# A change to a kernel

A Trainium2 kernel in Tile. Each change is traced through the code before it is run; then its result is given, and at the end why.

## The inputs

From the reference program:

~~~python
kernel_name = 'mk_seq_preln_d2_jaxref_r8_53b847'
~~~

The reference program's inputs, by name, type and shape:

~~~text
L0_attn_x: float32 [4, 1024, 128]
L0_attn_W_kv: float32 [128, 32]
L0_attn_g_kv: float32 [32]
L0_attn_W_kdec: float32 [32, 128]
L0_attn_W_vdec: float32 [32, 128]
L0_attn_W_q: float32 [128, 64]
L0_attn_W_qdec: float32 [64, 128]
L0_attn_W_krope: float32 [128, 512]
L0_attn_W_qrope: float32 [64, 512]
L0_attn_W_o: float32 [128, 128]
L0_ffn_router_w: float32 [128, 8]
L0_ffn_router_b: float32 [8]
L0_ffn_w1: float32 [8, 128, 1024]
L0_ffn_w2: float32 [8, 512, 128]
L1_attn_Wqkv: float32 [384, 128]
L1_attn_bqkv: float32 [384]
L1_attn_Wout: float32 [128, 128]
L1_attn_bout: float32 [128]
L1_attn_Wgate: float32 [128, 128]
L1_attn_bgate: float32 [128]
L1_attn_pos_bias: float32 [38, 16]
L1_ffn_ln_gamma: float32 [128]
L1_ffn_ln_beta: float32 [128]
L1_ffn_abel_w: float32 [128, 128]
L1_ffn_abel_b: float32 [128]
L1_ffn_moe_gate_w: float32 [128, 8]
L1_ffn_moe_gate_b: float32 [8]
L1_ffn_ew1: float32 [8, 128, 256]
L1_ffn_eb1: float32 [8, 256]
L1_ffn_ew2: float32 [8, 256, 128]
L1_ffn_eb2: float32 [8, 128]
L1_ffn_gens: float32 [3, 128, 128]
L1_ffn_gc_w: float32 [256, 1]
L1_ffn_gc_b: float32 [1]
~~~

## The kernel

This version passes the check below. Parts that the changes do not touch are left out, as marked.

~~~python
import itertools
from contextlib import ExitStack
import numpy as np
import concourse.bass as bass
import concourse.tile as tile
from concourse import bass_isa, mybir
from concourse.masks import make_identity
from concourse._compat import with_exitstack
F32 = mybir.dt.float32
BF16 = mybir.dt.bfloat16
I32 = mybir.dt.int32
AF = mybir.ActivationFunctionType
ALU = mybir.AluOpType
AX = mybir.AxisListType
PSUM = bass.MemoryType.PSUM
P = 128
B, T, D = 4, 1024, 128
NB = T // P
NT = B * NB
H = 16
NPAIR = H // 2
ROPE, HD = 32, 8
DQK = ROPE + HD
KVR, QR = 32, 64
LAT = QR + KVR
SLOT = 64
VSLOT = 32
VW = HD + 1
VCOLS = H * VW + VSLOT - VW
ATT_SCALE = 1.0 / float(np.sqrt(np.float32(DQK)))
NEG = -1e30
E, FFN = 8, 512
NFC = FFN // P
SORTED = ((0, NT - NB), (NT - NB, NT))
OFFSETS = list(range(0, 33))
FAR = [48, 64, 96, 128, 192]
NFAR, REACH = len(FAR), FAR[-1]
NO = len(OFFSETS)
MAXO = OFFSETS[-1]
WIN = MAXO + P
DIST = P - 1 + WIN
HSLOT = 32
VW = HD + 1
VCOLS = H * VW + VSLOT - VW
L1_SCALE = float(HD) ** -0.5
FF1 = 256
NROT = 3
EXPM_TERMS = 12
EXPM_STEPS = 20
LN_EPS = 1e-5
RMS_EPS = 1e-6
# ... lines 52 to 83 left out
def fused_layers(ctx: ExitStack, tc: tile.TileContext, a: dict, out: bass.AP):
    nc = tc.nc
    ctx.enter_context(nc.allow_non_contiguous_dma(reason="small per-partition vectors"))
    const = ctx.enter_context(tc.tile_pool(name="const", bufs=1))
    small = ctx.enter_context(tc.tile_pool(name="small", bufs=3))
    def load(name, shape, src, eng=None):
        t = const.tile(shape, F32, tag=name, name=name)
        (eng or nc.sync).dma_start(out=t, in_=src)
        return t
    def row_bcast(name, src, n):
        return load(name, [P, n], src.partition_broadcast(P), nc.gpsimd)
    gens = load("gens", [P, NROT, P], a["L1_ffn_gens"].rearrange("n p d -> p n d"))
    pow2 = row_bcast("pow2", a["c_pow2"][0], EXPM_STEPS)
    x = const.tile([P, NT, D], F32, tag="x", name="x")
    def load_x(b):
        nc.sync.dma_start(
            out=x[:, b * NB : (b + 1) * NB, :],
            in_=a["L0_attn_x"][b].rearrange("(i p) d -> p i d", p=P),
        )
    load_x(0)
    w_lat = const.tile([P, LAT], F32, tag="w_lat", name="w_lat")
    nc.scalar.dma_start(out=w_lat[:, :QR], in_=a["L0_attn_W_q"])
    nc.scalar.dma_start(out=w_lat[:, QR:], in_=a["L0_attn_W_kv"])
    g_lat = const.tile([LAT, 1], F32, tag="g_lat", name="g_lat")
# ... lines 108 to 110 left out
    w_dec = const.tile([LAT, 3 * H * HD], F32, tag="w_dec", name="w_dec")
# ... lines 112 to 115 left out
    w_qrope = const.tile([LAT, H * ROPE], F32, tag="w_qrope", name="w_qrope")
# ... lines 117 to 139 left out
    ident = const.tile([P, P], F32, tag="ident", name="ident")
    make_identity(nc, ident)
    ln_eps = const.tile([P, 1], F32, tag="ln_eps", name="ln_eps")
    nc.gpsimd.memset(ln_eps, LN_EPS)
    rms_eps = const.tile([P, 1], F32, tag="rms_eps", name="rms_eps")
    nc.gpsimd.memset(rms_eps, RMS_EPS)
    def layer_norm(src):
        stats = small.tile([P, NB, 6], F32, tag="ln_stats")
        mv = small.tile([P, NB, 2], F32, tag="ln_mv")
        for i in range(NB):
            nc.vector.bn_stats(stats[:, i, :], src[:, i, :])
        for i in range(NB):
            nc.vector.bn_aggr(mv[:, i, :], stats[:, i, :])
        rstd = small.tile([P, NB], F32, tag="ln_rstd")
        nc.scalar.activation(rstd, mv[:, :, 1], AF.Sqrt, bias=ln_eps)
        nc.vector.reciprocal(rstd, rstd)
        return mv, rstd
    def normalize(dst, src, mv, rstd, i):
        nc.vector.tensor_scalar(
            dst, src, mv[:, i, 0:1], rstd[:, i : i + 1], ALU.subtract, ALU.mult
        )
    def first_max(oh, l, eq):
        mx = small.tile([P, NB], F32, tag="fm_mx")
# ... lines 163 to 168 left out
        rank = small.tile([P, NB], F32, tag="fm_rank")
# ... lines 170 to 174 left out
    rot = const.tile([P, P], F32, tag="rot", name="rot")
    class Room:
        def __init__(self, *rooms):
            self.rooms = [[r, 0] for r in rooms]
# ... lines 179 to 193 left out
    mp = const.tile([P, NT], F32, tag="mp", name="mp")
    routed = []
    def route(t0, t1, room, ps_1, slack=1):
# ... lines 197 to 200 left out
        src_i = const.tile([P, nblk], I32, tag=f"src_i{t0}", name=f"src_i{t0}")
        ex_i = const.tile([P, nblk], I32, tag=f"ex_i{t0}", name=f"ex_i{t0}")
        pos_i = const.tile([P, nt], I32, tag=f"pos_i{t0}", name=f"pos_i{t0}")
# ... lines 204 to 222 left out
        for b in range(t0 // NB, t1 // NB):
# ... lines 224 to 228 left out
            for g in range(NB // 4):
# ... lines 230 to 238 left out
                ps = ps_1.tile([P, 512], F32, tag="ps1")
# ... lines 240 to 250 left out
                ps = ps_1.tile([P, 512], F32, tag="ps1")
# ... lines 252 to 272 left out
        ps = ps_1.tile([P, 512], F32, tag="ps1")
# ... lines 274 to 280 left out
        before = room([P, E])
# ... lines 282 to 349 left out
        ps = ps_1.tile([P, 512], F32, tag="ps1")
# ... lines 351 to 364 left out
    keep = ph0.enter_context(tc.tile_pool(name="keep", bufs=1))
    with ExitStack() as ph:
        pc = ph.enter_context(tc.tile_pool(name="a_c", bufs=1))
        pk = ph.enter_context(tc.tile_pool(name="a_k", bufs=2))
        pw = ph.enter_context(tc.tile_pool(name="a_w", bufs=2))
        ps_v = ph.enter_context(tc.tile_pool(name="a_ps_v", bufs=1, space=PSUM))
        ps_1 = ph.enter_context(tc.tile_pool(name="a_ps_1", bufs=7, space=PSUM))
        ph.enter_context(tc.manual_schedule(engines={mybir.EngineType.PE}))
        cmask = pc.tile([P, 512], F32, tag="cmask")
# ... lines 374 to 378 left out
        def rotate(nat, ps, i):
# ... lines 380 to 385 left out
            t2 = pw.tile([P, H, ROPE], F32, tag="rope2", bufs=1)
# ... lines 387 to 395 left out
        def heads_T(dst, nat, g, copy):
            ps = ps_1.tile([P, 512], F32, tag="ps1")
            for q in range(4):
                pr = g * 4 + q
                nc.tensor.transpose(
                    ps[:, q * P : (q + 1) * P],
                    nat[:, 2 * pr : 2 * pr + 2, :].rearrange("p h s -> p (h s)"),
                    ident,
                )
            copy(dst[:, g * 4 : g * 4 + 4, :], ps.rearrange("p (q t) -> p q t", t=P))
        norms = {}
        def latents(n):
# ... lines 408 to 410 left out
            for q in range(4):
                xn = pw.tile([P, D], F32, tag="xn_nat", bufs=4)
# ... lines 413 to 415 left out
            xnT = pw.tile([P, 512], F32, tag="xnT", bufs=1)
            ps = ps_1.tile([P, 512], F32, tag="ps1")
# ... lines 418 to 421 left out
            ps = ps_1.tile([P, 512], F32, tag="ps1")
# ... lines 423 to 427 left out
            lat = pw.tile([P, 4, LAT], F32, tag="lat", bufs=1)
            nc.vector.tensor_copy(lat, ps[:, : 4 * LAT].rearrange("p (q r) -> p q r", r=LAT))
            kvc = lat[:, :, QR:]
            sq = pw.tile([P, 4, KVR], F32, tag="sq", bufs=1)
            nc.vector.tensor_tensor(sq, kvc, kvc, ALU.mult)
            rms = small.tile([P, 4], F32, tag="rms")
# ... lines 434 to 440 left out
            ps = ps_1.tile([P, 512], F32, tag="ps1")
            for q in range(4):
                nc.tensor.transpose(ps[:LAT, q * P : (q + 1) * P], lat[:, q, :], ident)
            cT = pw.tile([LAT, 512], F32, tag="cT", bufs=1)
# ... lines 445 to 448 left out
        def operands():
# ... lines 450 to 454 left out
            for n in range(B * T // 512):
                b, c = divmod(n, 2)
                if c == 0:
                    kT = (keep, pk)[b % 2].tile([P, NPAIR, T], F32, tag="kT", bufs=1, name="kT")
                    va = pk.tile([P, NB, VCOLS], F32, tag="va")
                    nc.gpsimd.memset(va, 1.0)
                    vah = va[:, :, : H * VW].rearrange("p i (h d) -> p i h d", d=VW)
                qT = (pk if n % 3 else keep).tile(
# ... lines 463 to 466 left out
                for q in range(4):
# ... lines 468 to 474 left out
                    kn = pw.tile([P, H, SLOT], F32, tag="kn", bufs=1)
                    nc.gpsimd.memset(kn[:, :, DQK:], 1.0)
                    psk = ps_1.tile([P, 512], F32, tag="ps1")
# ... lines 478 to 480 left out
                    qn = pw.tile([P, H, SLOT], F32, tag="qn", bufs=1)
                    nc.gpsimd.memset(qn[:, :, DQK:], 0.0)
                    psc = ps_1.tile([P, 512], F32, tag="ps1")
# ... lines 484 to 489 left out
                    psq = ps_1.tile([P, 512], F32, tag="ps1")
# ... lines 491 to 511 left out
        def maxima(b, c, kT, va, qT):
            mxs = small.tile([P, 4, 2, H], F32, tag="mxs", bufs=2)
            def turn(m):
                ps = ps_1.tile([P, 512], F32, tag="ps1")
                for q in range(4):
                    nc.tensor.transpose(ps[:H, q * P : (q + 1) * P], m[:, q, :], ident)
                mT = small.tile([H, 512], F32, tag="mT", bufs=2)
                nc.scalar.copy(mT, ps[:H])
                for hh in range(2):
                    r = hh * SLOT + DQK
                    nc.sync.dma_start(
                        out=qT[r : r + 1, :, :], in_=mT[hh * NPAIR : (hh + 1) * NPAIR, :]
                    )
            def over():
                m = small.tile([P, 4, H], F32, tag="m", bufs=2)
                if c == 0:
                    nc.vector.tensor_scalar(m, mxs[:, :, 0, :], -1.0, None, ALU.mult)
                else:
                    nc.vector.tensor_reduce(
                        m, mxs.rearrange("p q k h -> p q h k"), AX.X, ALU.max, negate=True
                    )
                later(2, lambda: turn(m))
            for q in range(4):
                wide = (c * 4 + q + 1) * P
                for pr in range(NPAIR):
                    for k0 in range(0, wide, 512):
# ... lines 538 to 540 left out
                        for hh in range(2):
                            r0 = hh * SLOT
                            sc = ps_1.tile([P, 512], F32, tag="ps1")
# ... lines 544 to 563 left out
        def blocks_of(c):
            last = c * 4 + 3
            order = [kb for pair in zip(range(0, last), range(last, 0, -1)) for kb in pair]
            return list(dict.fromkeys(order))
        def attend(b, c, kT, va, qT):
            on = pw.tile([P, 4, D], F32, tag="on", bufs=1)
            def normalized(avs, g):
                ps = ps_1.tile([P, 512], F32, tag="ps1")
# ... lines 572 to 576 left out
                rden = small.tile([P, 4, 4], F32, tag="rden")
# ... lines 578 to 588 left out
            def turned():
                ps = ps_1.tile([P, 512], F32, tag="ps1")
                for q in range(4):
                    nc.tensor.transpose(ps[:, q * P : (q + 1) * P], on[:, q, :], ident)
                onT = pw.tile([P, 512], F32, tag="avs")
                nc.scalar.copy(onT, ps)
                later(1, lambda: projected(onT))
            def projected(onT):
                ps = ps_1.tile([P, 512], F32, tag="ps1")
                for q in range(4):
                    nc.tensor.matmul(
                        ps[:, q * D : (q + 1) * D], onT[:, q * P : (q + 1) * P], w_o,
                        start=True, stop=True,
                    )
                i0 = b * NB + c * 4
                xc = x[:, i0 : i0 + 4, :]
                nc.vector.tensor_tensor(
                    xc, xc, ps.rearrange("p (q d) -> p q d", d=D), ALU.add
                )
            order = blocks_of(c)
            for g in range(4):
                av = ps_v.tile([P, 512], F32, tag="av")
                for kb in order:
# ... lines 612 to 614 left out
                    def values(g=g, kb=kb, q0=q0, pts=pts, av=av):
                        for hl in range(4):
                            h = 4 * g + hl
                            nc.tensor.matmul(
                                av[hl * VSLOT : (hl + 1) * VSLOT, q0:],
                                va[:, kb, h * VW : h * VW + VSLOT],
                                pts[hl // 2][:, hl % 2, q0:],
                                start=(kb == order[0]), stop=(kb == order[-1]),
                                skip_group_check=True,
                            )
                        if kb == order[-1]:
                            avs = pw.tile([P, 512], F32, tag="avs")
                            nc.vector.tensor_copy(avs, av)
                            later(1, lambda: normalized(avs, g))
                    for pr in (2 * g, 2 * g + 1):
                        sts = []
                        for hh in range(2):
                            r0 = hh * SLOT
                            st = ps_1.tile([P, 512], F32, tag="ps1")
# ... lines 634 to 640 left out
                        pt = pw.tile([P, 2, 512], F32, tag="pt", bufs=4)
# ... lines 642 to 655 left out
        def later(steps, do):
            due.append([steps, do])
        def pass_step():
            for item in list(due):
                item[0] -= 1
                if item[0] <= 0:
                    due.remove(item)
                    item[1]()
        def exponential():
            mat = [P, NROT, P]
            def three():
                st = ps_1.tile([P, 512], F32, tag="ps1", name="ps1")
                return st[:, : NROT * P].rearrange("p (n d) -> p n d", d=P)
            norm = small.tile([P, NROT], F32, tag="x_norm", bufs=1)
            nc.vector.tensor_reduce(norm, gens, AX.X, ALU.add, apply_absolute_value=True)
            nc.gpsimd.partition_all_reduce(norm, norm, P, bass_isa.ReduceOp.max)
            over = small.tile([P, NROT, EXPM_STEPS], F32, tag="x_over", bufs=1)
            for n in range(NROT):
                nc.vector.tensor_scalar(over[:, n, :], pow2, norm[:, n : n + 1], None, ALU.is_lt)
            over_i = small.tile([P, NROT, EXPM_STEPS], I32, tag="x_over_i", bufs=1)
            nc.vector.tensor_copy(over_i, over)
            nc.vector.tensor_scalar(over, over, -0.5, 1.0, ALU.mult, ALU.add)
            scale = small.tile([P, NROT], F32, tag="x_scale", bufs=1)
            nc.vector.tensor_reduce(scale, over, AX.X, ALU.mult)
            am, at, R, RT = [
                pw.tile([P, 2, 512], F32, tag="pt", bufs=4, name="pt")[:, 0, : NROT * P]
# ... lines 682 to 725 left out
        making = operands()
        taking = (None for n in range(halves) for _ in maxima(*ready[n]))
        made = taken = 0
        def make(upto):
            nonlocal made
            while made < min(int(upto + 1e-6), halves * chunks):
                next(making)
                made += 1
        def take(upto):
            nonlocal taken
            while taken < min(int(upto + 1e-6), B * sum(items)):
                next(taking)
                taken += 1
        exping = exponential()
        first = 3 + chunks
        for k in range(first + items[0]):
            if k < first:
                make(k + 1)
            else:
                take(k + 1 - first)
                make(first + (k + 1 - first) * chunks // items[0])
                pass_step()
            if k % 2 == 0 or k > first + items[0] - 4:
                next(exping, None)
        for _ in exping:
            pass
        while due:
            pass_step()
        AHEAD = 0.7
        waiting = lambda: None
        w1 = w2 = None
        routing = iter(())
        def start_routing():
            rooms = (
                pk.tile([P, NPAIR, 512], F32, tag="qT", bufs=2, name="qT"),
                pw.tile([P, H, SLOT], F32, tag="kn", bufs=1, name="kn"),
                pk.tile([P, NB, VCOLS], F32, tag="va", name="va"),
            )
            return route(
                *SORTED[0], Room(*[r.rearrange("p i j -> p (i j)") for r in rooms]), ps_1
            )
        for n in range(halves):
            c = n % 2
            t0, m0 = taken, made
            def goals(p):
                if c == 0:
                    t1 = (n // 2 + 1) * sum(items)
                    return t0 + (t1 - t0) * min(1.0, p / 0.75), m0 + chunks * min(1.0, p / 0.95)
                now, ahead = min(1.0, p / 0.46), max(0.0, (p - 0.46) / 0.54)
                return (
                    t0 + items[0] * now + AHEAD * items[1] * ahead,
                    m0 + chunks * min(1.0, p / 0.38),
                )
# ... lines 779 to 782 left out
            for k, w in enumerate(weights):
                done += w
                t, m = goals(done / span)
                take((taken + t) / 2)
                following = next(steps)
                take(t)
                waiting()
                make(m)
                next(routing, None)
                pass_step()
                waiting = following
                if k == 1 and n == halves - 2:
                    routing = start_routing()
                    w1 = keep.tile([P, E, 2 * FFN], F32, tag="kT", name="w1")
                    for e in range(E):
                        nc.sync.dma_start(out=w1[:, e, :], in_=a["L0_ffn_w1"][e])
                if k == 1 and n == halves - 1:
                    w2 = keep.tile([P, E, NFC * D], F32, tag="qT", name="w2")
# ... lines 801 to 806 left out
        for _ in routing:
# ... lines 808 to 810 left out
    late = ctx.enter_context(
        tc.tile_pool(name="late", bufs=1, side="right", reuse_waits="tile")
    )
    ew1 = late.tile([P, E, FF1], F32, tag="ew1")
    ew2 = late.tile([P, E, FF1 // P, D], F32, tag="ew2")
    lw = ctx.enter_context(tc.tile_pool(name="late_w", bufs=1, side="right", reuse_waits="tile"))
    first_xnT = lw.tile([P, T], F32, tag="f_xnT")
    ph1 = ctx.enter_context(ExitStack())
    oc = ph1.enter_context(tc.tile_pool(name="o_c", bufs=1, side="right", reuse_waits="tile"))
    with ph0 as ph:
        one = ph.enter_context(tc.tile_pool(name="f_1", bufs=1, reuse_waits="tile"))
        pw = ph.enter_context(tc.tile_pool(name="f_p", bufs=2, reuse_waits="tile"))
        ps_h = ph.enter_context(tc.tile_pool(name="f_ps_h", bufs=2, space=PSUM, reuse_waits="tile"))
        ps_t = ph.enter_context(tc.tile_pool(name="f_ps_t", bufs=1, space=PSUM, reuse_waits="tile"))
        ps_1 = ph.enter_context(tc.tile_pool(name="f_ps_1", bufs=2, space=PSUM, reuse_waits="tile"))
        ps_y = ph.enter_context(tc.tile_pool(name="f_ps_y", bufs=1, space=PSUM, reuse_waits="tile"))
        ph.enter_context(tc.manual_schedule(
            engines={mybir.EngineType.PE, mybir.EngineType.DVE, mybir.EngineType.Pool}
        ))
        def of_group(j):
            g = int(j >= routed[0][0])
            return routed[g], j - g * routed[0][0]
        xgs, xgTs = {}, {}
        def fetch(j):
            (_, src_i, _, xn_d, _, _), k = of_group(j)
            xgs[j] = pw.tile([P, D], F32, tag="xg", bufs=6, name="xg")
            nc.gpsimd.indirect_dma_start(
                out=xgs[j][:, :], out_offset=None, in_=xn_d[:, :],
                in_offset=bass.IndirectOffsetOnAxis(ap=src_i[:, k : k + 1], axis=0),
            )
        def turn(j):
            ps = ps_1.tile([P, 512], F32, tag="ps1")
            nc.tensor.transpose(ps[:, :P], xgs.pop(j), ident)
            xgTs[j] = pw.tile([P, P], F32, tag="xgT", bufs=3, name="xgT")
            nc.vector.tensor_copy(xgTs[j], ps[:, :P])
        def front(j):
# ... lines 847 to 849 left out
            pa = ps_h.tile([P, 512], F32, tag="pa")
# ... lines 851 to 854 left out
            sa = pw.tile([P, 512], F32, tag="sa", bufs=3)
            nc.scalar.activation(sa, pa, AF.Silu)
            pg = ps_h.tile([P, 512], F32, tag="pg")
# ... lines 858 to 861 left out
            hw = pw.tile([P, 512], F32, tag="hw", bufs=3)
            nc.vector.tensor_tensor(hw, sa, pg, ALU.mult)
            return hw, e
        def back(j, hw, e):
            (_, _, _, _, y_d, _), k = of_group(j)
            ps = ps_t.tile([P, 512], F32, tag="ps2")
# ... lines 868 to 871 left out
            hT = pw.tile([P, 512], F32, tag="hT", bufs=3)
            nc.scalar.copy(hT, ps)
            yield
            y = ps_y.tile([P, 512], F32, tag="y")
# ... lines 876 to 881 left out
            ys = pw.tile([P, D], F32, tag="ys", bufs=4)
# ... lines 883 to 886 left out
        def tables():
            nonlocal w_qk, b_qk, even, b_qkv, by_far, by_query, by_key
            pos_n = one.tile([NO + 1, H], F32, tag="pos_n")
            nc.gpsimd.memset(pos_n, NEG)
            nc.sync.dma_start(out=pos_n[:NO], in_=a["L1_attn_pos_bias"][:NO])
            pick = one.tile([NO + 1, DIST], F32, tag="pick")
# ... lines 893 to 895 left out
            ps = ps_1.tile([P, 512], F32, tag="ps1")
            nc.tensor.matmul(ps[:H, :DIST], pos_n, pick, start=True, stop=True)
            bias = one.tile([H, DIST], F32, tag="bias")
            nc.vector.tensor_copy(bias, ps[:H, :DIST])
            rev = one.tile([H, DIST], F32, tag="rev")
# ... lines 901 to 905 left out
            w_qk = oc.tile([P, 2, H, HSLOT], F32, tag="w_qk")
# ... lines 907 to 911 left out
            b_qk = oc.tile([P, 3, 4], F32, tag="b_qk")
            nc.gpsimd.memset(b_qk, 0.0)
            bq = a["L1_attn_bqkv"][: 2 * D].rearrange("(j g l d) -> j l d g", j=2, l=4, d=HD)
            for j in range(3):
                for hl in range(4)[slice(0, 4) if j == 0 else slice(j - 1, 4, 2)]:
                    nc.sync.dma_start(
                        out=b_qk[hl * HSLOT : hl * HSLOT + HD, j, :], in_=bq[min(j, 1), hl]
                    )
            nc.vector.tensor_scalar(b_qk[:, 0, :], b_qk[:, 0, :], L1_SCALE, None, ALU.mult)
            ninth = oc.tile([P, 2], F32, tag="ninth")
# ... lines 922 to 925 left out
            even = oc.tile([P, 2], F32, tag="even")
            nc.sync.dma_start(out=even, in_=a["c_even"])
            b_qkv = oc.tile([P, 3 * D], F32, tag="b_qkv")
            nc.gpsimd.dma_start(out=b_qkv, in_=a["L1_attn_bqkv"].partition_broadcast(P))
            nc.vector.tensor_scalar(b_qkv[:, :D], b_qkv[:, :D], L1_SCALE, None, ALU.mult)
            far_n = one.tile([P, NFAR, H], F32, tag="far_n")
# ... lines 932 to 935 left out
            far_m = one.tile([P, NB * NFAR], F32, tag="far_m")
            nc.sync.dma_start(out=far_m, in_=a["c_far"])
            by_far = oc.tile([P, NB, NFAR, H], F32, tag="by_far")
# ... lines 939 to 945 left out
            by_query = oc.tile([P, H, WIN], F32, tag="by_query")
            by_key = oc.tile([P, H, WIN], F32, tag="by_key")
# ... lines 948 to 964 left out
        def statistics():
            first_norm.extend(layer_norm(x[:, :NB, :]))
            yield
# ... lines 968 to 988 left out
        room = one.tile([P, 3584], F32, tag="room")
        aside = [route(*SORTED[1], Room(room), ps_1, slack=2), tables()]
        def piece():
            while aside:
                try:
                    next(aside[0])
                    return
                except StopIteration:
                    aside.pop(0)
# ... lines 998 to 1004 left out
        for j in range(total + 2):
            if j + ahead == first:
                while len(routed) < 2:
                    piece()
            if j + ahead < total:
# ... lines 1010 to 1015 left out
            if j - 1 in backs:
                next(backs[j - 1])
            piece()
            if j - 2 in backs:
                next(backs.pop(j - 2))
            if j - 2 == first:
                for b in range(B - 2):
                    aside.append(outputs(b, pw.tile([P, NB, D], F32, tag="yg", name="yg")))
# ... lines 1024 to 1027 left out
    def prepare(b, ps_1, xnT, xl, xn_of, wT_of, narrow):
        rows = iter(range(6))
        def row():
            return narrow[:, next(rows)]
        xb = x[:, b * NB : (b + 1) * NB, :]
        def stats_of(src):
            stats = small.tile([P, NB, 6], F32, tag="ln_stats")
            mv = small.tile([P, NB, 2], F32, tag="ln_mv")
# ... lines 1036 to 1041 left out
            rstd = small.tile([P, NB], F32, tag="ln_rstd")
# ... lines 1043 to 1046 left out
        def normalized(dst, src, mv, rstd, i):
            eng = (nc.vector, nc.gpsimd)[i % 2]
            eng.tensor_scalar(
                dst, src, mv[:, i, 0:1], rstd[:, i : i + 1], ALU.subtract, ALU.mult
            )
# ... lines 1052 to 1057 left out
        for g in range(NB // 4):
# ... lines 1059 to 1062 left out
            ps = ps_1.tile([P, 512], F32, tag="ps1")
# ... lines 1064 to 1069 left out
        ps = ps_1.tile([P, 512], F32, tag="ps1")
# ... lines 1071 to 1087 left out
        e2 = small.tile([P, NB], F32, tag="e2")
# ... lines 1089 to 1091 left out
        p1 = small.tile([P, NB], F32, tag="p1")
# ... lines 1093 to 1105 left out
        for c in range(T // 512):
            ps = ps_1.tile([P, 512], F32, tag="ps1")
# ... lines 1108 to 1118 left out
    with ph1 as ph:
        pk = ph.enter_context(tc.tile_pool(name="o_k", bufs=2, reuse_waits="tile"))
        pw = ph.enter_context(tc.tile_pool(name="o_p", bufs=2, reuse_waits="tile"))
        ps_v = ph.enter_context(tc.tile_pool(name="o_ps_v", bufs=1, space=PSUM, reuse_waits="tile"))
        ps_s = ph.enter_context(tc.tile_pool(name="o_ps_s", bufs=2, space=PSUM, reuse_waits="tile"))
        ps_1 = ph.enter_context(tc.tile_pool(name="o_ps_1", bufs=3, space=PSUM, reuse_waits="tile"))
        av = ps_v.tile([P, 512], F32, tag="av")
        zero = pw.tile([P, P], F32, tag="zero", bufs=1)
        nc.gpsimd.memset(zero, 0.0)
        due = []
        def later(steps, do):
            due.append([steps, do])
        def pass_step():
            for item in list(due):
                item[0] -= 1
                if item[0] <= 0:
                    due.remove(item)
                    item[1]()
# ... lines 1137 to 1139 left out
        def shared(b):
            xnT = pk.tile([P, T], F32, tag="xnT")
            gT = pk.tile([P, T], F32, tag="gT")
            va = pk.tile([P, NB, VCOLS], F32, tag="va")
            on = pk.tile([P, NB, D], F32, tag="on")
# ... lines 1145 to 1154 left out
            xb = x[:, b * NB : (b + 1) * NB, :]
            mv, rstd = layer_norm(xb) if b > 0 else first_norm
            for c in range(T // 512):
                ps = ps_1.tile([P, 512], F32, tag="ps1")
                for q in range(4):
                    xn = pw.tile([P, D], F32, tag="xn_nat", bufs=4)
# ... lines 1161 to 1170 left out
            def of_tokens(c, j):
                ps = ps_1.tile([P, 512], F32, tag="ps1")
                for q in range(4):
                    nc.tensor.matmul(
                        ps[:, q * D : (q + 1) * D],
                        xnT[:, c * 512 + q * P : c * 512 + (q + 1) * P],
                        w_qkv[:, j * D : (j + 1) * D], start=True, stop=True,
                    )
                return ps.rearrange("p (q d) -> p q d", q=4)
            def store(d, c, tile):
                r = d.shape[0] - T + c * 512
                nc.sync.dma_start(
                    out=d[r : r + 512, :].rearrange("(q p) d -> p q d", p=P), in_=tile
                )
            for c in range(T // 512):
                for j in range(2):
                    ps = of_tokens(c, j)
                    stage = pw.tile([P, 4, D], F32, tag="stage")
                    bias = b_qkv[:, j * D : (j + 1) * D].unsqueeze(1).to_broadcast([P, 4, D])
                    if j == 0:
                        nc.vector.scalar_tensor_tensor(
                            stage, ps, L1_SCALE, bias, ALU.mult, ALU.add
                        )
                    else:
                        nc.vector.tensor_tensor(stage, ps, bias, ALU.add)
                    store((q_d, k_d)[j], c, stage)
                    yield
            for c in range(T // 512):
                tok = slice(c * 512, (c + 1) * 512)
                ps = ps_1.tile([P, 512], F32, tag="ps1")
# ... lines 1201 to 1212 left out
                stage = pw.tile([P, 4, D], F32, tag="stage")
# ... lines 1214 to 1216 left out
        def chunk_of_operands(n, c):
            b, g = units[n]
            xnT = of[b][0]
            qT, kT = made[n]
            tok = slice(c * 512, (c + 1) * 512)
            for j in range(2):
                ps = ps_1.tile([P, 512], F32, tag="ps1")
                nc.tensor.matmul(
                    ps, w_qk[:, j, 4 * g : 4 * g + 4, :].rearrange("p h s -> p (h s)"),
                    xnT[:, tok], start=True, stop=True,
                )
                if j == 0:
                    nc.scalar.activation(
                        qT[:, tok], ps, AF.Identity, bias=b_qk[:, 0, g : g + 1],
                        scale=L1_SCALE,
                    )
                else:
                    for pl in range(2):
                        nc.scalar.activation(
                            kT[:, pl, tok], ps, AF.Identity,
                            bias=b_qk[:, 1 + pl, g : g + 1], scale=even[:, pl : pl + 1],
                        )
                yield
        def operands(n):
            b, g = units[n]
            sharing = shared(b) if g == 0 else iter(())
            if n > 0:
                yield from sharing
            made[n] = (
                pk.tile([P, T], F32, tag="qT", bufs=3, name="qT"),
                pk.tile([P, 2, T], F32, tag="kT", bufs=3, name="kT"),
            )
            for c in range(T // 512):
                if n == 0:
                    next(sharing)
                    if c > 0:
                        yield
                yield from chunk_of_operands(n, c)
            yield from sharing
        class Far:
            shape = [P, NB, NFAR, 4]
            def __init__(self, n):
                self.b, self.g = units[n]
            def rows_of(self, d, tag):
                t = pw.tile([P, NB * NFAR, 4 * HD], F32, tag=tag, bufs=1, name=tag)
                for o, off in enumerate(FAR):
                    nc.sync.dma_start(
                        out=t.rearrange("p (i o) d -> p i o d", o=NFAR)[:, :, o, :],
                        in_=d[REACH - off : REACH - off + T, self.g * 32 : (self.g + 1) * 32]
                        .rearrange("(i p) d -> p i d", p=P),
                    )
                return t
            def load_keys(self):
                self.k = self.rows_of(rows[self.b][1], "far_k")
                self.q = pw.tile([P, NB, 4 * HD], F32, tag="far_q", bufs=1, name="far_q")
                nc.sync.dma_start(
                    out=self.q,
                    in_=rows[self.b][0][:, self.g * 32 : (self.g + 1) * 32].rearrange(
                        "(i p) d -> p i d", p=P
                    ),
                )
            def load_values(self):
                self.v = self.rows_of(rows[self.b][2], "far_v")
            def scores(self):
                prod = pw.tile([P, NB * NFAR, 4 * HD], F32, tag="far_prod", bufs=1, name="prod")
                nc.gpsimd.tensor_tensor(
                    prod.rearrange("p (i o) d -> p i o d", o=NFAR),
                    self.k.rearrange("p (i o) d -> p i o d", o=NFAR),
                    self.q.unsqueeze(2).to_broadcast([P, NB, NFAR, 4 * HD]), ALU.mult,
                )
                part = prod.rearrange("p r (h d) -> p r h d", d=HD)
                for n in (4, 2):
                    nc.gpsimd.tensor_tensor(
                        part[:, :, :, :n], part[:, :, :, :n], part[:, :, :, n : 2 * n], ALU.add
                    )
                self.s = pw.tile([P, NB * NFAR, 4], F32, tag="far_s", name="far_s")
                nc.gpsimd.tensor_tensor(self.s, part[:, :, :, 0], part[:, :, :, 1], ALU.add)
                nc.gpsimd.tensor_tensor(
                    self.s, self.s,
                    by_far[:, :, :, 4 * self.g : 4 * self.g + 4].rearrange("p i o h -> p (i o) h"),
                    ALU.add,
                )
            def maxima(self):
                self.m = small.tile([P, NB, 4], F32, tag="far_m", name="far_m")
                nc.vector.tensor_reduce(
                    self.m, self.s.rearrange("p (i o) h -> p i h o", o=NFAR), AX.X, ALU.max
                )
            def subtract(self, mxs):
                s = self.s.rearrange("p (i o) h -> p i o h", o=NFAR)
                nc.gpsimd.tensor_tensor(
                    s, s, mxs.rearrange("p l i -> p i l").unsqueeze(2).to_broadcast(self.shape),
                    ALU.subtract,
                )
            def values(self):
                s = self.s.rearrange("p (i o) h -> p i o h", o=NFAR)
                nc.scalar.activation(self.s, self.s, AF.Exp)
                prod = pw.tile([P, NB * NFAR, 4 * HD], F32, tag="far_prod", bufs=1, name="prod")
                nc.gpsimd.tensor_tensor(
                    prod.rearrange("p r (h d) -> p r h d", d=HD),
                    self.v.rearrange("p r (h d) -> p r h d", d=HD),
                    self.s.unsqueeze(3).to_broadcast([P, NB * NFAR, 4, HD]), ALU.mult,
                )
                self.sums = []
                for part, w, tag in (
                    (prod.rearrange("p (i o) d -> p i o d", o=NFAR), 4 * HD, "far_v_sum"),
                    (s, 4, "far_sum"),
                ):
                    t = pw.tile([P, NB, w], F32, tag=tag, name=tag)
                    nc.gpsimd.tensor_tensor(
                        part[:, :, :2], part[:, :, :2], part[:, :, 2:4], ALU.add
                    )
                    nc.gpsimd.tensor_tensor(t, part[:, :, 0], part[:, :, 1], ALU.add)
                    nc.gpsimd.tensor_tensor(t, t, part[:, :, 4], ALU.add)
                    self.sums.append(t)
        fars = {}
        maxs_of = {}
        def maxima(n):
            b, g = units[n]
            qT, kT = made[n]
            mxs = pw.tile([P, 4, NB], F32, tag="mxs")
            maxs_of[n] = mxs
            for i in range(NB):
                k0 = max(0, i * P - MAXO)
                w = (i + 1) * P - k0
                sc = ps_s.tile([P, 2, 512], F32, tag="st", name="sc")
                for pl in range(2):
                    for hh in range(2):
                        r0 = hh * 2 * HSLOT
                        nc.tensor.matmul(
                            sc[:, hh, pl * 256 : pl * 256 + w],
                            qT[r0 : r0 + 2 * HSLOT, i * P : (i + 1) * P],
                            kT[r0 : r0 + 2 * HSLOT, pl, k0 : k0 + w], start=True, stop=True,
                        )
                sm = pw.tile([P, 4, WIN], F32, tag="sm", bufs=1)
# ... lines 1351 to 1356 left out
            def over():
                near = mxs.rearrange("p l i -> p i l")
                nc.vector.tensor_tensor(near, near, fars[n].m, ALU.max)
                later(1, turn)
            def turn():
                ps = ps_1.tile([P, 512], F32, tag="ps1")
                nc.tensor.transpose(ps[: 4 * NB, :P], mxs.rearrange("p l i -> p (l i)"), ident)
                mT = pw.tile([4 * NB, P], F32, tag="mT")
                nc.scalar.activation(mT, ps[: 4 * NB, :P], AF.Copy, scale=-1.0)
                for hl in range(4):
                    r = hl * HSLOT + HD
                    nc.sync.dma_start(
                        out=qT[r : r + 1, :].rearrange("o (i t) -> o i t", t=P),
                        in_=mT[hl * NB : (hl + 1) * NB, :],
                    )
            later(1, over)
        def attend(n):
            b, g = units[n]
            qT, kT = made.pop(n)
            gT, va, on = of[b][1:]
            avs = {}
            def normalized(c):
                ps = ps_1.tile([P, 512], F32, tag="ps1")
# ... lines 1380 to 1383 left out
                pv = ps.rearrange("p (q h s) -> p q h s", q=4, s=VSLOT)
                fv, fs = fars[n].sums
                rden = small.tile([P, 4, 4], F32, tag="rden")
                nc.vector.tensor_tensor(
# ... lines 1388 to 1402 left out
            def turned(c):
                ps = ps_1.tile([P, 512], F32, tag="ps1")
                for q in range(4):
                    nc.tensor.transpose(
                        ps[:, q * P : (q + 1) * P], on[:, c * 4 + q, :], ident
                    )
                acc = pw.tile([P, 512], F32, tag="acc")
                nc.vector.tensor_tensor(acc, ps, gT[:, c * 512 : (c + 1) * 512], ALU.mult)
                later(1, lambda: projected(c, acc))
            def projected(c, acc):
                po = ps_1.tile([P, 512], F32, tag="ps1")
                for q in range(4):
                    o = po[:, q * D : (q + 1) * D]
                    nc.tensor.matmul(
                        o, acc[:, q * P : (q + 1) * P], w_out, start=True, stop=True
                    )
                xt = x[:, b * NB + c * 4 : b * NB + c * 4 + 4, :]
                nc.vector.tensor_tensor(
                    xt, xt, po.rearrange("p (q d) -> p q d", d=D), ALU.add
                )
            for kb in range(NB):
                q0 = kb * P
                w = min(WIN, T - q0)
                st = ps_s.tile([P, 2, 512], F32, tag="st")
                for pl in range(2):
                    for hh in range(2):
                        r0 = hh * 2 * HSLOT
                        nc.tensor.matmul(
                            st[:, hh, pl * 256 : pl * 256 + w],
                            kT[r0 : r0 + 2 * HSLOT, pl, q0 : q0 + P],
                            qT[r0 : r0 + 2 * HSLOT, q0 : q0 + w],
                            start=True, stop=True,
                        )
                sb = pw.tile([P, 4, WIN], F32, tag="sb")
# ... lines 1437 to 1440 left out
                pt = pw.tile([P, 4, WIN], F32, tag="pt")
                nc.scalar.activation(pt[:, :, :w], sb[:, :, :w], AF.Exp)
                def values(kb=kb, q0=q0, w=w, pt=pt):
                    cut = min(w, 512 - q0 % 512)
                    for lo, hi in ((0, cut), (cut, w)):
                        if lo == hi:
                            continue
                        for hl in range(4):
                            hv = (4 * g + hl) * VW
                            c0 = (q0 + lo) % 512
                            nc.tensor.matmul(
                                av[hl * VSLOT : (hl + 1) * VSLOT, c0 : c0 + hi - lo],
                                va[:, kb, hv : hv + VSLOT],
                                pt[:, hl, lo:hi],
                                start=(kb == 0), stop=(kb == NB - 1),
                                skip_group_check=True,
                            )
                    c, q = divmod(kb, 4)
                    if q == 0:
                        avs[c] = pw.tile([P, 512], F32, tag="avs", name="avs")
                    cols = slice(q * P, (q + 1) * P)
                    nc.scalar.copy(avs[c][:, cols], av[:, cols])
                    if c == 0:
                        nc.scalar.copy(av[:, cols], zero)
                    if q == 3:
                        later(2, lambda: normalized(c))
                yield values
        units = [(b, g) for b in range(B) for g in range(4)]
        lead = 3
        ph.enter_context(tc.manual_schedule(
            engines={mybir.EngineType.PE, mybir.EngineType.DVE, mybir.EngineType.Pool}
        ))
        making = itertools.chain(operands(0), operands(1))
        for _ in range(3):
            next(making)
        maxs = (None for n in range(len(units)) for _ in maxima(n))
        spare = pk.tile([P, NB, D], F32, tag="on", name="on")
        last = itertools.chain(*[outputs(b, spare) for b in range(B - 2, B)])
        fars[0] = Far(0)
        for k in range(NB + lead):
            next(maxs)
            for _ in range(2):
                next(making, None)
            if k == 3:
                fars[0].load_keys()
            if k == 4:
                fars[0].scores()
                fars[0].load_values()
            if k == 7:
                fars[1] = Far(1)
                fars[1].load_keys()
            if k == NB:
                fars[0].maxima()
            if k == NB + 1:
                fars[0].subtract(maxs_of.pop(0))
                fars[1].scores()
            if k == NB + 2:
                fars[0].values()
            pass_step()
        waiting = []
        preparing = None
        def prepare_first():
            yield from prepare(
                0, ps_1, first_xnT,
                pk.tile([P, T], F32, tag="gT", name="gT").rearrange("p (i d) -> p i d", d=D),
                lambda: pw.tile([P, D], F32, tag="xn_nat", bufs=4, name="xn_nat"),
                lambda: pw.tile([P, 512], F32, tag="acc", name="acc")[:E],
                pk.tile([P, NB, D], F32, tag="on", name="on").rearrange(
                    "p i d -> p (i d)"
                )[:, : 6 * NB * E].rearrange("p (r i e) -> p r i e", r=6, e=E),
            )
        for n in range(len(units)):
            making = operands(n + 2) if n + 2 < len(units) else preparing
            if n + 3 == len(units):
                preparing = prepare_first()
            attending = attend(n)
            for s in range(NB):
                next(maxs, None)
                following = [next(attending)]
                for values in waiting:
                    values()
                for _ in range(1 if n + 2 < len(units) and units[n + 2][1] else 3):
                    next(making, None)
                if n > 0:
                    next(last, None)
                if s == NB - lead - 1 and n + 2 < len(units):
                    for _ in making:
                        pass
                if n + 1 < len(units):
                    if s == 3:
                        fars[n + 1].maxima()
                        fars[n + 1].load_values()
                    if s == 6:
                        fars[n + 1].subtract(maxs_of.pop(n + 1))
                if n + 2 < len(units):
                    if s == 3:
                        fars[n + 2] = Far(n + 2)
                        fars[n + 2].load_keys()
                    if s == 6:
                        fars[n + 2].scores()
                if n + 1 < len(units) and s == 7:
                    fars[n + 1].values()
                pass_step()
                waiting = following
            fars.pop(n - 1, None)
        for values in waiting:
            values()
        while due:
            pass_step()
        for _ in preparing:
            pass
    with ExitStack() as ph:
        one = ph.enter_context(tc.tile_pool(name="m_1", bufs=1, reuse_waits="tile"))
        pw = ph.enter_context(tc.tile_pool(name="m_p", bufs=2, reuse_waits="tile"))
        ps_h = ph.enter_context(tc.tile_pool(name="m_ps_h", bufs=4, space=PSUM, reuse_waits="tile"))
        ps_y = ph.enter_context(tc.tile_pool(name="m_ps_y", bufs=2, space=PSUM, reuse_waits="tile"))
        ps_1 = ph.enter_context(tc.tile_pool(name="m_ps_1", bufs=2, space=PSUM, reuse_waits="tile"))
        ph.enter_context(tc.manual_schedule(engines={mybir.EngineType.PE}))
        NF = FF1 // P
        steps = E * NF
        nchunk = B * T // 512
        wbs, wTs, hds, abs_, mTs = {}, {}, {}, {}, {}
        ones = one.tile([P, P], F32, tag="ones")
        nc.gpsimd.memset(ones, 1.0)
        abel_b = one.tile([P, 4, D], F32, tag="abel_b")
        nc.gpsimd.memset(abel_b, 0.0)
        eb2 = one.tile([P, D], F32, tag="eb2")
# ... lines 1568 to 1573 left out
        def prepare_next(b):
            yield from prepare(
                b, ps_1, pw.tile([P, T], F32, tag="xnT", name="xnT"),
                pw.tile([P, NB, D], F32, tag="xl", bufs=1, name="xl"),
                lambda: pw.tile([P, D], F32, tag="xn", bufs=8, name="xn"),
                lambda: pw.tile([E, 512], F32, tag="wT", name="wT"),
                pw.tile([P, 6, NB, E], F32, tag="narrow", bufs=1, name="narrow"),
            )
        def load_weights(k):
            b, c = divmod(k, T // 512)
            wTs[k] = pw.tile([P, 512], F32, tag="wTc", name="wTc")
            nc.gpsimd.memset(wTs[k], 0.0)
            nc.sync.dma_start(out=wTs[k][:E], in_=prepared[b][1][c][:, :])
            for e in range(E):
                wbs[k, e] = pw.tile([P, 512], F32, tag="wb", bufs=E + 2, name="wb")
                nc.sync.dma_start(
                    out=wbs[k, e], in_=prepared[b][1][c][e].partition_broadcast(P)
                )
        def hidden(n):
# ... lines 1593 to 1595 left out
            ps = ps_h.tile([P, 512], F32, tag="phd")
# ... lines 1597 to 1600 left out
            hd = pw.tile([P, 512], F32, tag="hd", bufs=6)
# ... lines 1602 to 1604 left out
        def abel(k):
            b, c = divmod(k, T // 512)
            xc = prepared[b][0][:, c * 512 : (c + 1) * 512]
            ps = ps_1.tile([P, 512], F32, tag="ps1")
# ... lines 1609 to 1617 left out
            ab = pw.tile([P, 4, D], F32, tag="ab")
# ... lines 1619 to 1621 left out
        def mixed(k):
            b, c = divmod(k, T // 512)
            ab = abs_.pop(k)
            ms = pw.tile([P, 512], F32, tag="ms")
            nc.scalar.copy(ms, mTs.pop(k))
            gl = pw.tile([P, 4, 2, D], F32, tag="gl")
# ... lines 1628 to 1631 left out
            ps = ps_1.tile([P, 512], F32, tag="ps1")
# ... lines 1633 to 1641 left out
            mix = pw.tile([P, 4, D], F32, tag="mix")
            nc.vector.tensor_tensor(mix, moe, ab, ALU.subtract)
            yield
            gate = small.tile([P, 4], F32, tag="gate")
# ... lines 1646 to 1664 left out
        def piece():
            while aside:
                try:
                    next(aside[0])
                    return
                except StopIteration:
                    aside.pop(0)
# ... lines 1672 to 1675 left out
        for n in range(nchunk * steps):
            k, s = divmod(n, steps)
            b, c = divmod(k, T // 512)
            if s == 0:
                if k > 0:
                    aside.append(mixed(k - 1))
                aside.append(abel(k))
                if c == 0 and b + 1 < B:
                    aside.append(prepare_next(b + 1))
            if s == steps - ahead and k + 1 < nchunk:
                while c == 1 and aside:
                    piece()
                load_weights(k + 1)
# ... lines 1689 to 1691 left out
            if s == 0:
                mTs[k] = mT = ps_y.tile([P, 512], F32, tag="mT", name="mT")
                nc.tensor.matmul(mT, eb2, wTs[k], start=True, stop=False)
            e, f = divmod(s, NF)
            nc.tensor.matmul(
# ... lines 1697 to 1701 left out
_TRANSPOSED = ("L1_attn_Wqkv", "L1_attn_Wgate", "L1_attn_Wout")
def kernel(**inputs):
# ... lines 1704 to 1714 left out
    for name, v in given.items():
        arrays[f"in_{name}"] = v
        args[name] = nc.dram_tensor(
            f"in_{name}", v.shape, mybir.dt.from_np(v.dtype), kind="ExternalInput"
        ).ap()
    out = nc.dram_tensor("out_0", (B, T, D), F32, kind="ExternalOutput").ap()
# ... lines 1721 to 1725 left out
~~~

## The check

Each version is built for the chip and then run in the instruction-level simulator with its race detector on. The run must end, and the outputs must be finite and agree with the reference within bounds. A version can fail by a data race, a semaphore race, a deadlock, NaN or inf, wrong values, a read of memory that it has not written, or a refusal by the build. The simulator fills memory that was never written with NaN and refuses most reads of bytes that still belong to an earlier tile. Tile gives a tile its slot at its first write; tiles of one tag take their slots in the order in which the code first writes them, while other ready work may be reordered; a deadlock over slots is found when the kernel is built.

## Change 1, to the kernel above

~~~diff
--- before.py
+++ after.py
@@ -1137,6 +1137,7 @@
         of = {}
         made = {}
         rows = {}
+        sharers = {}
         def shared(b):
             xnT = pk.tile([P, T], F32, tag="xnT")
             gT = pk.tile([P, T], F32, tag="gT")
@@ -1239,7 +1240,9 @@
                 yield
         def operands(n):
             b, g = units[n]
-            sharing = shared(b) if g == 0 else iter(())
+            if g == 0 and b not in sharers:
+                sharers[b] = shared(b)
+            sharing = sharers[b] if g == 0 else iter(())
             if n > 0:
                 yield from sharing
             made[n] = (
@@ -1248,9 +1251,10 @@
             )
             for c in range(T // 512):
                 if n == 0:
-                    next(sharing)
-                    if c > 0:
-                        yield
+                    for _ in range(1 if c == 0 else 5):
+                        next(sharing)
+                        if c > 0:
+                            yield
                 yield from chunk_of_operands(n, c)
             yield from sharing
         class Far:
@@ -1468,7 +1472,10 @@
         units = [(b, g) for b in range(B) for g in range(4)]
         lead = 3
         ph.enter_context(tc.manual_schedule(
-            engines={mybir.EngineType.PE, mybir.EngineType.DVE, mybir.EngineType.Pool}
+            engines={
+                mybir.EngineType.PE, mybir.EngineType.DVE, mybir.EngineType.Pool,
+                mybir.EngineType.SP,
+            }
         ))
         making = itertools.chain(operands(0), operands(1))
         for _ in range(3):
@@ -1481,10 +1488,11 @@
             next(maxs)
             for _ in range(2):
                 next(making, None)
+            if k == 2:
+                fars[0].load_keys()
             if k == 3:
-                fars[0].load_keys()
-            if k == 4:
                 fars[0].scores()
+            if k == 5:
                 fars[0].load_values()
             if k == 7:
                 fars[1] = Far(1)
@@ -1519,8 +1527,13 @@
                 following = [next(attending)]
                 for values in waiting:
                     values()
-                for _ in range(1 if n + 2 < len(units) and units[n + 2][1] else 3):
-                    next(making, None)
+                for _ in range(1 if n + 2 < len(units) and units[n + 2][1] else 3 if n + 2 >= len(units) else 2):
+                    if next(making, making) is making and n + 2 < len(units):
+                        b, g = units[n + 2]
+                        if g > 1 and b + 1 < B:
+                            if b + 1 not in sharers:
+                                sharers[b + 1] = shared(b + 1)
+                            next(sharers[b + 1], None)
                 if n > 0:
                     next(last, None)
                 if s == NB - lead - 1 and n + 2 < len(units):
~~~

### Trace

**Step 1. Hunks in order.**
- H1 adds a Python dict `sharers`.
- H2: `operands(n)` takes its `shared(b)` generator from `sharers[b]`. No buffer changes.
- H3: for `n == 0`, one `next(sharing)` before chunk 0 and five, each followed by a yield, before chunk 1. It touches xnT, stage and the DRAM rows q_d and k_d.
- H4 adds `mybir.EngineType.SP` to `manual_schedule`. SP DMAs are issued in code order: stores, `turn` rows and Far loads.
- H5: `fars[0].load_keys()` moves from k=3 to k=2, `scores` from 4 to 3, `load_values` from 4 to 5.
- H6: the advance count becomes 1, 3 or 2. When `making` is exhausted and g > 1, one piece of `shared(b + 1)` is taken early. It touches tags xnT, gT, va, on (o_k, bufs=2), stage, xn_nat, the ln tags, ps1 and `x`.

Parts of shared, outputs, normalized, maxima, operands, prepare and kernel are left out.

**Step 2. Does H2 lose or repeat a piece?**
`if g == 0 and b not in sharers` creates each generator once, and H6 tests the same dict. When operands((b+1,0)) is built, `yield from sharing` continues the partly consumed generator, or finishes at once. H6 needs g > 1 for units[n+2], while `yield from sharing` runs only for g == 0, so no generator is entered twice. For g > 0, `sharing` is `iter(())`. `next(making, making) is making` is true only on exhaustion. At n = 14 and 15, `making` is `preparing`, which n = 13 set, so it is not None. The assignment `b, g = units[n + 2]` overwrites outer names, but printed nested functions take b and g as parameters or assign their own.

**Step 3. Start-up, counted.**
The code `next(sharing)` before each chunk shows one piece of `shared` per xnT chunk. The printed loop then gives four q/k pieces. Yields of operands(0) are:
- 1, 2: chunk 0
- 3: xnT chunk 1
- 4 to 7: q and k stores
- 8, 9: chunk 1
- 10 onward: the v/gate loop

Three are taken before the k loop and two in each trip. At k=0, `next(maxs)` reads qT and kT of block 0, and three yields have covered chunk 0. At k=4, i=4 reads columns from 512−32 up. 3+8 = 11 yields are past, so chunk 1 (9) is written. At k=8, maxima(1) starts after 19 calls of `next` on `making`. The number of yields before operands(1) equals the old number (2+1+2+4+rest), so only their order moved. Chunk 1 still reads an xnT that yield 3 completed.

**Step 4. Does `load_keys` at k=2 read unwritten DRAM rows?**
It stands after two `next(making)` calls, so 3+6 = 9 yields are past. All four stores lie at or before yield 7, because `store(...)` precedes its `yield`. The DMAs therefore have written rows to depend on. `scores` at k=3 follows the load. `load_values` at k=5 has 15 yields behind it, where k=4 had 13, so it moved away from the v stores. Far(1).load_keys at k=7 takes far_k (bufs=1), whose reader is `scores` at k=3. Far(1).load_values at n=0, s=3 takes far_v, whose reader is `values` at k=10. No inversion appears.

**Step 5. Timing of the early pieces.**
At n=(b,0), operands((b,2)) has four yields, taken at s=0..3. At s=4 the next call is exhausted and the first piece of shared(b+1) is taken. s=5, 6, 7 take three more, and n=(b,1) takes another four, eight in all. At n=(b,2) two more are taken in each step. Far(n+2).load_keys for (b+1,0) is at s=3 of n=(b,2). Six pieces (two xnT, four q/k) are needed, and eight are already done. The drain at s = 8−3−1 = 4 finishes the rest. load_values for that unit comes at s=3 of n=(b,3), after the drain. For b=3, `b + 1 < B` is false, so no shared(4) arises.

**Step 6. Do the bufs=2 tags of o_k deadlock?**
For xnT, va and gT, tiles of b+1 take the slots of b−1.
- xnT: its last reader is operands((b−1,3)), made at n=(b−1,1), long before.
- va: `values` for kb=7 of (b−1,3) runs from `waiting` at n=(b,0), s=0. The earliest write of the new va is at s=4, even if left-out lines fill it in the first piece.
- gT: that same `values` calls `later(2, lambda: normalized(c))`, which runs in the pass at s=1. The delay to `turned` is left out; a delay of one gives s=2, two gives s=3. `acc` reads gT inside `turned`. Even a gT write in the first piece, at s=4, stands behind both.
- on: its printed uses are in attend and in `spare`, and the early `tile()` call takes no slot, since the slot comes at the first write.

The code order of last reads before first writes thus holds for these delays.

**Step 7. Is `x` of the next batch final when shared(b+1) normalizes it early?**
`layer_norm(xb)` for b=1 now runs at n=0, s=4. Outputs for batches 0 and 1 were appended in the earlier phase by `for b in range(B - 2)`. Batch 2 is now read at n=4, s=4. `last` is `outputs(2), outputs(3)`, one next per step for n > 0, so 24+4 = 28 nexts precede it. Batch 3 is read at n=8, s=4, after 60. Before the change the figures were 40 and 72. The body of outputs is left out. One or two yields per 128-token block give 8 or 16 per batch, inside 28 and 60. More than 28 for batch 2 would give wrong values; no printed line shows that. `attend` writes x only for its own b in `projected`, which does not touch b+1.

**Step 8. Does SP in code order close a cycle?**
Each SP DMA depends on things earlier in the code. A store reads a stage filled just before it; `turn` reads mT, copied by ScalarE before the DMA. A cycle needs a first write whose old slot is still used later in the code.
- far_k and far_q at s=3 of n follow `scores` of Far(n+1), at s=6 of n−1.
- far_v at s=3 for n+1 follows `values` of Far(n), at s=7 of n−1.
- stage (bufs=2): each tile is read by its own store before the next is created.

PE, DVE and Pool keep the same code order, so waits point backwards. Issue order does not order completion: the Trainium skill says a dependent DMA must wait on the first one's semaphore. Tile derives its semaphores from tracked accesses, independently of the manual order, so the row stores and Far loads keep their waits.

**Step 9. Shared temporaries.**
mv and rstd of shared(b+1) serve only its first two pieces, at s=4 and 5 of n=(b,0). No printed layer_norm intervenes. ps1 (bufs=3) tiles are written and evacuated within a piece. qT and kT (bufs=3) are allocated at the same n as before. No tile grows and no tag is added, so space is unchanged. Operands and engines of each instruction are as before.

**Step 10. Forecast.**
No fault was followed to a failure. The riskiest access is the early `layer_norm` of x for batch 2, which rests on 28 `next(last, None)` calls ahead of it and on a left-out generator. Next is the gT slot, covered by `later(2, ...)` followed by s=4. The DRAM reads at k=2 are closed by nine yields against the seven needed. A pass is expected, with the remaining doubt on the left-out lines of outputs and shared.

Verdict before the run: it passes the check (chance of passing: 84 in 100).

### Result

The version passed the check. It also gave the right result on a Trainium2 chip.

## Why change 1 passed

A near version produced NaN or inf:

~~~text
NonfiniteError: v_d0_11431 has 14848 nan elements, 45.3125%
~~~

From that version to this one:

~~~diff
--- before.py
+++ after.py
@@ -1368,7 +1368,10 @@
                 mT = pw.tile([4 * NB, P], F32, tag="mT")
                 nc.scalar.activation(mT, ps[: 4 * NB, :P], AF.Copy, scale=-1.0)
-                nc.sync.dma_start(
-                    out=qT[HD::HSLOT, :].rearrange("l (i t) -> l i t", t=P), in_=mT.rearrange("(l i) t -> l i t", l=4),
-                )
+                for hl in range(4):
+                    r = hl * HSLOT + HD
+                    nc.sync.dma_start(
+                        out=qT[r : r + 1, :].rearrange("o (i t) -> o i t", t=P),
+                        in_=mT[hl * NB : (hl + 1) * NB, :],
+                    )
             later(1, over)
         def attend(n):
@@ -1490,4 +1493,5 @@
             if k == 3:
                 fars[0].scores()
+            if k == 5:
                 fars[0].load_values()
             if k == 7:
~~~

The easiest place to break was the start-up order of v rows in DRAM. `load_values` reads `rows[self.b][2]`, and a read traced before the store has no write to wait for. Here it stands under `if k == 5:`, after 3 + 2·6 = 15 calls of `next(making, None)` or `next(making)`. The near version had it at `k == 3`, after 3 + 2·4 = 11.

The message fits that exactly. One load in `rows_of` covers T·32 = 1024·32 = 32768 elements, and 45.3125% of that is 14848, or 464 rows of 32. With `off` = 48 the load spans rows 192 − 48 = 144 to 1168. `store` puts chunk 1 at `r = d.shape[0] - T + c * 512`, which is row 704 if the tensor has REACH + T rows. Rows 704 to 1168 are 464: v's second chunk was not yet written, and the name `v_d0_11431` suits v of batch 0. So that store comes after the 11th yield and, as the pass shows, by the 15th; its exact yield is in left-out lines. The previous passing kernel loaded after 13 calls, and the new order leaves v's pieces at the same yield numbers, 10 onward. The rule comes from the code and the message.

The trace in hindsight. One detail is false: Step 6 gives the printed uses of `on` as those in `attend` and `spare`, but `prepare_first` takes a tile of tag `on` too. It runs only from n = 14, after every `shared(b)` is finished, so the forecast does not turn on it. Step 4 decided the case, but only in part: its counts of 15 and 13 recount correctly, yet it closed with "so it moved away from the v stores" and never compared v's second chunk with the rows that `off` = 48 reads. It tested unwritten DRAM rows for q and k, not for v, where the near version broke. Step 10 named the early `layer_norm` as riskiest and left v out.

Steps 3, 4, 6 and 7 rest on left-out bodies of `shared`, `normalized` and `outputs`. The pass settles that, in this build, 28 calls suffice for batch 2, the gT slot raises no deadlock, and SP in code order closes no cycle. No second fault was named. The near version also differs in the DMA of `turn`, but that DMA writes qT and not v, so it cannot make this message.

To carry over. When a change moves a DRAM read among generator pieces, count the calls before it and check that every chunk its row range touches has its store earlier in code order, for v as well as q and k.
